# A change to a kernel

A Trainium2 kernel in raw Bass. Each change is traced through the code before it is run; then its result is given, and at the end why.

## The inputs

From the reference program:

~~~python
kernel_name = 'mk_flamingo_gated_d2_seqx_r8_975eb1'
~~~

The reference program's inputs, by name, type and shape:

~~~text
x: float32 [8, 128, 128]
ctx_1024: float32 [8, 128, 128]
g_xattn: float32 [2]
g_ffn: float32 [2]
L0_xattn_w_q: float32 [128, 128]
L0_xattn_b_q: float32 [128]
L0_xattn_w_k: float32 [128, 128]
L0_xattn_b_k: float32 [128]
L0_xattn_w_v: float32 [128, 128]
L0_xattn_b_v: float32 [128]
L0_xattn_w_o: float32 [128, 128]
L0_xattn_b_o: float32 [128]
L0_ffn_w_gate: float32 [512, 128]
L0_ffn_w_up: float32 [512, 128]
L0_ffn_w_down: float32 [128, 512]
L1_xattn_Wq: float32 [128, 128]
L1_xattn_bq: float32 [128]
L1_xattn_Wk: float32 [128, 128]
L1_xattn_bk: float32 [128]
L1_xattn_Wv: float32 [128, 128]
L1_xattn_bv: float32 [128]
L1_xattn_Wo: float32 [128, 128]
L1_xattn_bo: float32 [128]
L1_ffn_Wg: float32 [16, 128]
L1_ffn_We_gate: float32 [16, 64, 128]
L1_ffn_We_up: float32 [16, 64, 128]
L1_ffn_We_down: float32 [16, 128, 64]
L1_ffn_Ws_gate: float32 [256, 128]
L1_ffn_Ws_up: float32 [256, 128]
L1_ffn_Ws_down: float32 [128, 256]
L1_ffn_Wsg: float32 [1, 128]
~~~

## The kernel

This version passes the check below. Parts that the changes do not touch are left out, as marked.

~~~python
from contextlib import ExitStack
import numpy as np
import concourse.bass as bass
from concourse import mybir
F32 = mybir.dt.float32
BF16 = mybir.dt.bfloat16
ALU = mybir.AluOpType
ACT = mybir.ActivationFunctionType
AX = mybir.AxisListType
B, S, D = 8, 128, 128
H, DK = 16, 8
NG, NJ = 8, 2
# ... lines 13 to 17 left out
INNER = 512
KEYS = 8
HALF = 4
NE, HID, SHARED = 16, 64, 256
NR = NE + 1
# ... lines 23 to 28 left out
A_WQ, A_WK, A_WV, A_WO, A_ID, A_BO, A_BV = (128 * k for k in range(7))
A_BQ, A_BK, A_GX, A_GF = 896, 897, 898, 900
A_COLS = 902
L_WQ, L_WK, L_WV, L_WO, L_SEES, L_BO, L_BQ = (128 * k for k in range(7))
L_BK, L_BV = 896, 897
L_COLS = 898
def build(nc, x, ctxT, aw, fw, lw, sel, ew, out):
    es = ExitStack()
    with es:
        def sb(name, shape, dt=F32):
            return es.enter_context(nc.sbuf_tensor(name, shape, dt))
        def sem(name):
            return es.enter_context(nc.semaphore(name))
        bank = [es.enter_context(nc.psum_tensor(f"bank{i}", [128, 512], F32)) for i in range(8)]
        x_all = sb("x_all", [128, B * D])
        cT = sb("cT", [128, B * S])
# ... lines 45 to 49 left out
        lws = sb("lws", [128, L_COLS])
        sels = sb("sels", [3 * NR, NC * 128], BF16)
        ews = sb("ews", [128, NC * 3 * 128 + NR])
        tg = sb("tg", [128, 4])
        stats = sb("stats", [128, B * 6])
        mv = sb("mv", [128, B * 2])
        ve = sb("ve", [128, B])
        mhalf = sb("mhalf", [128, B])
        rstd = sb("rstd", [128, B])
        ident = a[:, A_ID:A_ID + 128]
        values = sb("values", [128, B * D])
        vm = sb("vm", [128, VH + VH + 128])
        W = HALF * 128
# ... lines 63 to 65 left out
        rest1 = sb("rest1", [128, 4, W])
        parts = sb("parts", [128, 4, 3, W], BF16)
        qx = sb("qx", [128, NG, B * S], BF16)
        kx = sb("kx", [128, NG, NJ, B * S], BF16)
        mx = sb("mx", [128, NB, 4])
        sx = sb("sx", [128, NB, W])
        pr = sb("pr", [128, NB, W])
# ... lines 73 to 78 stand in the diff
        fabs = sb("fabs", [128, 3])
        fmean = sb("fmean", [128, 3])
# ... lines 81 to 84 left out
        fq = sb("fq", [128, 3, INNER], BF16)
# ... lines 86 to 91 left out
        f_xqT = sb("f_xqT", [128, B * S], BF16)
        f_sil = kxf[:, 2 * B * D:3 * B * D].rearrange("p (u n) -> p u n", u=2)
        f_h = kxf[:, 3 * B * D:4 * B * D].rearrange("p (u n) -> p u n", u=2)
        f_ah = sb("f_ah", [128, 2, 4])
        f_ht = kxf[:, 4 * B * D:5 * B * D].rearrange("p (u n) -> p u n", u=2)
        f_hq = sb("f_hq", [128, 2, INNER], BF16)
        f_hqT = sb("f_hqT", [128, 2, INNER], BF16)
        kb, vb = xn, xnT
        kq = sb("kq", [128, 2, W])
        vo = sb("vo", [128, 2, W])
        n3, nT3 = full[:, 0:2, :], full[:, 2:4, :]
        s3 = rest1[:, 2:4, :]
        p3, pT3 = sx[:, 0:2, :], sx[:, 2:4, :]
        pn3 = pr[:, 0:2, :]
        m3 = sb("m3", [128, 2, HALF * H])
        l3 = sb("l3", [128, 2, HALF * H])
        n4 = sb("n4", [128, 2, W])
        nT4 = sb("nT4", [128, 2, W])
# ... lines 110 to 119 left out
        wt = sb("wt", [128, B, NR])
        whi = sb("whi", [128, B, 3, NR], BF16)
        wr1 = sb("wr1", [128, B, NR])
        wr2 = sb("wr2", [128, B, NR])
        wT = sb("wT", [3 * NR, B * S], BF16)
        e_sil = full[:, 0:2, :]
# ... lines 126 to 132 stand in the diff
            f_xstep f_deqr f_xqr f_xqTp f_xqTs f_gp f_up f_silr f_hr f_hstep f_htr f_hqr f_hTp f_hTs f_yp f_res
            k3p k3s v3p v3s kqp kqs vop vos n3r t3p t3s s3p m3r s3r p3r l3r r3r pn3r pt3p pt3s y3p x3r
            n4r t4p t4s lgp lgs r_top r_two r_rest r_chosen r_le r_ex r_exc r_den r_rden r_wt r_split wTp wTs
            e_Gp e_gp e_up e_silr e_tr e_hr e_yp e_res""".split()
        sm = {n: sem(n) for n in names}
        block = es.enter_context(nc.Block())
        def diagonal(u, half):
            at = u * VH + 64 * half
# ... lines 141 to 147 stand in the diff
        def _(sp):
            sp.dma_start(x_all[:, :], x).then_inc(sm["ld_x"], 16)
            sp.dma_start(a[:, :], aw).then_inc(sm["ld_a"], 16)
            sp.dma_start(fws[:, :], fw).then_inc(sm["ld_f"], 16)
            for s in range(2):
                sp.wait_ge(sm["kx_zero1" if s else "kx_zero"], 1)
                for part, done in enumerate(("p_hi", "p_mid", "p_lo")):
                    sp.wait_ge(sm[done], 2 * s + 1)
# ... lines 156 to 165 left out
        def _(pool):
# ... lines 167 to 174 left out
            nc.gpsimd.memset(mhalf[:, :], -0.5).then_inc(sm["const_ok"], 1)
            nc.gpsimd.memset(top2[:, :, :], 3e38).then_inc(sm["const_ok"], 1)
# ... lines 177 to 187 stand in the diff
            pool.wait_ge(sm["vm_zero"], 1)
            for u in range(2):
                nc.gpsimd.memset(diagonal(u, 1 - u), 1.0).then_inc(sm["vm_ok"], 1)
            def pack_queries(s):
                for part, done in enumerate(("p_hi", "p_mid", "p_lo")):
                    pool.wait_ge(sm[done], 2 * s + 2)
# ... lines 194 to 205 left out
            for m in range(3):
                nc.gpsimd.tensor_scalar(fq32[:, bass.ts(m, INNER)], fws[:, bass.ts(m, INNER)], fscale[:, m:m + 1],
                                        MAGIC, ALU.mult, ALU.add).then_inc(sm["w_r32"], 1)
# ... lines 209 to 211 left out
                                        ALU.subtract, ALU.min).then_inc(sm["w_clipd"], 1)
            for m in range(3):
# ... lines 214 to 229 stand in the diff
            act.dma_start(cT[:, 0:W], ctxT[:, 0:W]).then_inc(sm["ld_c"], 16)
            act.dma_start(cT[:, W:2 * W], ctxT[:, W:2 * W]).then_inc(sm["ld_c"], 16)
            act.dma_start(lws[:, :], lw).then_inc(sm["ld_l"], 16)
            act.dma_start(sels[:, :], sel).then_inc(sm["ld_s"], 16)
            act.wait_ge(sm["ld_a"], 16)
            nc.scalar.activation(tg[:, :], a[:, A_GX:A_GX + 4], ACT.Tanh).then_inc(sm["gates_ok"], 1)
            act.wait_ge(sm["gates_ok"], 1)
            nc.scalar.activation(gbo[:, :], a[:, A_BO:A_BO + D], ACT.Copy, scale=tg[:, 0:1]).then_inc(sm["gbo_ok"], 1)
            def project_copy(m):
                bias = a[:, A_BQ:A_BQ + 1] if m % 2 else a[:, A_BK:A_BK + 1]
# ... lines 240 to 267 left out
            def attn(n, first, last):
                def pT_copy(j):
                    act.wait_ge(sm["a_T"], 4 * n + j + 1)
                    if not first or j >= 2:
                        act.wait_ge(sm["a_PV"], 4 * n + j - 1)
                    nc.scalar.activation(pT[:, j % 2, :], bank[4 + j % 2][:, :], ACT.Copy).then_inc(sm["a_Ts"], 1)
                pT_copy(0)
                exp(n, 3, first)
                pT_copy(1)
                masked_values(n, 1, first)
                if not last:
                    exp(n + 1, 0)
                pT_copy(2)
                if not last:
                    exp(n + 1, 1)
                pT_copy(3)
                sums_copy(n, 0)
                if not last:
                    masked_values(n + 1, 0)
                    exp(n + 1, 2)
                sums_copy(n, 1)
# ... lines 289 to 293 left out
            attn(0, True, False)
            with act.Fori(1, B - 1) as n:
                attn(n, False, False)
# ... lines 297 to 303 stand in the diff
                nc.scalar.activation(f_sil[:, u, :], bank[1 + u][:, :], ACT.Silu,
                                     scale=f_deq[:, 0, bass.ds(n, 1)]).then_inc(sm["f_silr"], 1)
            def hidden_scale(n, u):
                act.wait_ge(sm["f_hstep"], STEPS2 * n + 3)
                nc.scalar.activation(f_ht[:, u, :], f_h[:, u, :], ACT.Identity,
                                     scale=f_ah[:, u, 2:3]).then_inc(sm["f_htr"], 1)
            def hT_copy(n, u):
# ... lines 311 to 354 stand in the diff
                nc.scalar.activation(ex[:, s * HALF:(s + 1) * HALF, :], le[:, s * HALF:(s + 1) * HALF, :],
                                     ACT.Exp).then_inc(sm["r_ex"], 1)
            def wT_copy(s):
# ... lines 358 to 374 stand in the diff
                    act.wait_ge(sm["e_tr"], k - 1)
# ... lines 376 to 399 stand in the diff
            V.memset(kx[:, :, :, 0:W].bitcast(F32), 0.0).then_inc(sm["kx_zero"], 1)
# ... lines 401 to 407 stand in the diff
                for b in range(HALF):
                    last = normalize(xn[:, s, b * D:(b + 1) * D], HALF * s + b)
                last.then_inc(sm["a_xn"], 1)
# ... lines 411 to 439 left out
            V.tensor_tensor(fdown[:, :], fclip[:, 2:3], tg[:, 2:3], ALU.mult).then_inc(sm["w_deq"], 1)
            def heads_out(n):
# ... lines 442 to 444 left out
                for u in range(2):
                    V.tensor_tensor(oT[64 * u:64 * u + 64, :], bank[6 + u][64 * u:64 * u + 64, 0:S],
                                    rl[64 * u:64 * u + 64, :], ALU.mult).then_inc(sm["a_on"], 1)
            def residual(n):
# ... lines 449 to 458 stand in the diff
                                    ALU.max).then_inc(sm["a_mx"], 1)
                def sub(j):
                    dve.wait_ge(sm["a_mx"], 4 * n + j + 1)
                    if before:
                        dve.wait_ge(sm["a_exp"], 4 * n + j - 3)
                    V.tensor_tensor(sx[:, j, :].rearrange("p (h k) -> p h k", h=4),
                                    bank[j][:, :].rearrange("p (h k) -> p h k", h=4),
                                    mx[:, j, :].unsqueeze(2).to_broadcast([128, 4, S]),
                                    ALU.subtract).then_inc(sm["a_sub"], 1)
                top(0)
                sub(0)
                top(1)
                sub(1)
                top(2)
                if before2:
# ... lines 474 to 480 stand in the diff
                    heads_out(n - 1)
# ... lines 482 to 492 stand in the diff
                    last = normalize(f_xn[:, b * D:(b + 1) * D], b)
                last.then_inc(sm["f_xstep"], 1)
            def x_quantize(s):
                hs = slice(s * HALF, (s + 1) * HALF)
                at = lambda k: XSTEPS * s + k
                cols = lambda t: t[:, s * W:(s + 1) * W]
                seqs = lambda t: cols(t).rearrange("p (b d) -> p b d", d=D)
                dve.wait_ge(sm["f_xstep"], at(1))
                V.tensor_reduce(f_a[:, 0, hs], seqs(f_xn), AX.X, ALU.max,
                                apply_absolute_value=True).then_inc(sm["f_xstep"], 1)
                dve.wait_ge(sm["f_xstep"], at(2))
                V.tensor_scalar(f_a[:, 1, hs], f_a[:, 0, hs], QMIN, 1.0 / 127.0, ALU.max, ALU.mult)\
                    .then_inc(sm["f_xstep"], 1)
                dve.wait_ge(sm["f_xstep"], at(3))
                V.reciprocal(f_a[:, 2, hs], f_a[:, 1, hs]).then_inc(sm["f_xstep"], 1)
                V.tensor_scalar(f_deq[:, 0, hs], f_a[:, 1, hs], fclip[:, 0:1], None, ALU.mult).then_inc(sm["f_deqr"], 1)
                V.tensor_scalar(f_deq[:, 1, hs], f_a[:, 1, hs], fclip[:, 1:2], None, ALU.mult).then_inc(sm["f_deqr"], 1)
                dve.wait_ge(sm["f_xstep"], at(4))
                V.tensor_tensor(seqs(f_t), seqs(f_xn), f_a[:, 2, hs].unsqueeze(2).to_broadcast([128, HALF, D]),
                                ALU.mult).then_inc(sm["f_xstep"], 1)
# ... lines 513 to 531 stand in the diff
                V.tensor_scalar(f_hq[:, u, :], f_ht[:, u, :], MAGIC, MAGIC,
# ... lines 533 to 543 stand in the diff
                dve.wait_ge(sm["f_silr"], n + 1)
                V.scalar_tensor_tensor(f_h[:, u, :], bank[3 + u][:, :], f_deq[:, 1, bass.ds(n, 1)], f_sil[:, u, :],
                                       ALU.mult, ALU.mult).then_inc(sm["f_hr"], 1)
                dve.wait_ge(sm["f_hr"], n + 1)
                V.tensor_reduce(f_ah[:, u, 0:1], f_h[:, u, :], AX.X, ALU.max,
                                apply_absolute_value=True).then_inc(sm["f_hstep"], 1)
                dve.wait_ge(sm["f_hstep"], at(1))
                V.tensor_scalar(f_ah[:, u, 1:2], f_ah[:, u, 0:1], QMIN, 1.0 / 127.0, ALU.max, ALU.mult)\
                    .then_inc(sm["f_hstep"], 1)
                if before:
                    hidden_round(n - 1, 1 - u)
                dve.wait_ge(sm["f_hstep"], at(2))
                V.reciprocal(f_ah[:, u, 2:3], f_ah[:, u, 1:2]).then_inc(sm["f_hstep"], 1)
                if before2:
                    ffn_residual(n - 2, u)
# ... lines 559 to 572 stand in the diff
                    last = normalize(dst[:, s, b * D:(b + 1) * D], HALF * s + b)
                last.then_inc(sm[done], 1)
# ... lines 575 to 585 stand in the diff
                dve.wait_ge(sm["p3r"], s + 1)
                V.tensor_reduce(m3[:, s, :].rearrange("p (b h) -> p b h", h=H),
                                p3[:, s, :].rearrange("p (b j h) -> p b h j", b=HALF, h=H), AX.X,
                                ALU.add).then_inc(sm["l3r"], 1)
                dve.wait_ge(sm["l3r"], s + 1)
                V.reciprocal(l3[:, s, :], m3[:, s, :]).then_inc(sm["r3r"], 1)
                dve.wait_ge(sm["r3r"], s + 1)
                V.tensor_tensor(pn3[:, s, :].rearrange("p (b j h) -> p b j h", b=HALF, h=H),
                                p3[:, s, :].rearrange("p (b j h) -> p b j h", b=HALF, h=H),
                                l3[:, s, :].rearrange("p (b h) -> p b h", h=H).unsqueeze(2)
                                .to_broadcast([128, HALF, KEYS, H]), ALU.mult).then_inc(sm["pn3r"], 1)
            def residual3(s):
# ... lines 598 to 607 stand in the diff
                dve.wait_ge(sm["const_ok"], 3)
                dve.wait_ge(sm["lgs"], s + 1)
                for b in range(s * HALF, (s + 1) * HALF):
                    V.max(top8[:, b, :], lg[:, b, 0:NE]).then_inc(sm["r_top"], 1)
                V.tensor_scalar(le[:, hs, NE:NR], lg[:, hs, NE:NR], -1.0, None, ALU.mult).then_inc(sm["r_le"], 1)
                dve.wait_ge(sm["r_top"], HALF * (s + 1))
                V.tensor_tensor(le[:, hs, 0:NE], lg[:, hs, 0:NE], top8[:, hs, 0:1].to_broadcast([128, HALF, NE]),
# ... lines 615 to 622 left out
            def router_weights(s):
                hs = slice(s * HALF, (s + 1) * HALF)
# ... lines 625 to 633 left out
                V.tensor_tensor(wt[:, hs, 0:NE], exc[:, hs, 0:NE], rden[:, hs, 0:1].to_broadcast([128, HALF, NE]),
                                ALU.mult).then_inc(sm["r_wt"], 1)
                V.tensor_copy(wt[:, hs, NE:NR], rden[:, hs, 1:2]).then_inc(sm["r_wt"], 1)
                dve.wait_ge(sm["r_wt"], 2 * s + 2)
                V.tensor_copy(whi[:, hs, 0, :], wt[:, hs, :]).then_inc(sm["r_split"], 1)
                dve.wait_ge(sm["r_split"], 4 * s + 1)
                V.tensor_tensor(wr1[:, hs, :], wt[:, hs, :], whi[:, hs, 0, :], ALU.subtract).then_inc(sm["r_split"], 1)
                dve.wait_ge(sm["r_split"], 4 * s + 2)
# ... lines 642 to 665 stand in the diff
                dve.wait_ge(sm["e_yp"], NC * (s + 1))
                xs = x_all[:, s * W:(s + 1) * W]
                V.scalar_tensor_tensor(xs, bank[6 + s][:, :], tg[:, 3:4], xs, ALU.mult, ALU.add)\
                    .then_inc(sm["e_res"], 1)
            for k in range(2 * NC):
# ... lines 671 to 673 left out
                V.tensor_tensor(e_t[:, u, :], e_sil[:, u, :], bank[2 + u][:, :], ALU.mult).then_inc(sm["e_tr"], 1)
                dve.wait_ge(sm["e_tr"], k + 1)
                dve.wait_ge(sm["e_Gp"], k + 1)
                if k >= 2:
# ... lines 678 to 687 stand in the diff
            moe_residual(1)
        @block.tensor
        def _(pe):
            mm = nc.tensor.matmul
# ... lines 692 to 694 left out
            def q_proj(s):
                pe.wait_ge(sm["a_xn"], s + 1)
                for b in range(HALF):
                    last = nc.tensor.transpose(bank[6 + s][:, b * S:(b + 1) * S], xn[:, s, b * D:(b + 1) * D], ident)
# ... lines 699 to 709 left out
            for s in range(2):
                for b in range(HALF):
                    last = mm(bank[4 + s][:, b * D:(b + 1) * D], cT[:, (HALF * s + b) * S:(HALF * s + b + 1) * S],
# ... lines 713 to 720 left out
            def score(n, j, first):
# ... lines 722 to 727 left out
                for t in range(2):
                    last = mm(bank[j][:, t * 2 * S:(t + 1) * 2 * S], qx[:, 2 * j + t, bass.ts(n, S)],
                              kx[:, 2 * j + t, :, bass.ts(n, S)], start=False, stop=(t == 1))
                last.then_inc(sm["a_S"], 1)
            def attn(n, first, last_one):
# ... lines 733 to 735 left out
                def transposes(j):
# ... lines 737 to 739 left out
                    for g in range(4):
                        last = nc.tensor.transpose(bank[4 + j % 2][:, g * S:(g + 1) * S],
                                                   pr[:, j, g * S:(g + 1) * S], ident)
                    last.then_inc(sm["a_T"], 1)
                def pv(j):
# ... lines 745 to 753 left out
                    for g in range(4):
                        h = 4 * j + g
                        last = mm(bank[6 + u][:, 0:S], vm[:, h * 128:(h + 1) * 128], pT[:, j % 2, g * S:(g + 1) * S],
# ... lines 757 to 779 left out
            attn(0, True, False)
            with pe.Fori(1, HALF - 1) as n:
                attn(n, False, False)
            pe.wait_ge(sm["packed_k1"], 16 * 16)
            pe.wait_ge(sm["packed_q1"], 16 * 8)
# ... lines 785 to 886 stand in the diff
            def expert(c):
                return [ews[:, (3 * c + m) * 128:(3 * c + m + 1) * 128] for m in range(3)]
            def hidden_proj(k):
# ... lines 890 to 892 left out
                mm(bank[u][:, :], expert(c)[0], nT4[:, s, :], start=True, stop=True).then_inc(sm["e_gp"], 1)
# ... lines 894 to 896 left out
            def spread_weights(k):
# ... lines 898 to 901 left out
                mm(bank[4 + u][:, :], sels[:, c * 128:(c + 1) * 128], wT[:, s * W:(s + 1) * W],
                   start=True, stop=True).then_inc(sm["e_Gp"], 1)
            def down_proj(k):
                s, c, u = k // NC, k % NC, k % 2
                pe.wait_ge(sm["e_hr"], k + 1)
                for b in range(HALF):
# ... lines 908 to 929 stand in the diff
            for k in range(2 * NC):
                if k + 1 < 2 * NC:
# ... lines 932 to 942 stand in the diff
    import ml_dtypes
# ... lines 944 to 971 left out
    down = down_chunks(np.concatenate([i["L1_ffn_We_down"].transpose(1, 0, 2).reshape(D, NE * HID),
# ... lines 973 to 984 left out
~~~

## The check

Each version is built for the chip and then run in the instruction-level simulator with its race detector on. The run must end, and the outputs must be finite and agree with the reference within bounds. A version can fail by a data race, a semaphore race, a deadlock, NaN or inf, wrong values, a read of memory that it has not written, or a refusal by the build. The simulator fills memory that was never written with NaN and refuses most reads of bytes that still belong to an earlier tile.

## Change 1, to the kernel above

~~~diff
--- before.py
+++ after.py
@@ -73,6 +73,7 @@
         pT = sb("pT", [128, 2, W])
         gbo = sb("gbo", [128, D])
         gbo3 = sb("gbo3", [128, D])
+        table = sb("table", [128, 2])
         lsum = sb("lsum", [128, S])
         rl = sb("rl", [128, S])
         oT = sb("oT", [128, S])
@@ -126,7 +127,7 @@
         e_t = full[:, 2:4, :]
         e_h = rest1[:, 0:2, :]
         names = """ld_x ld_c ld_a ld_f ld_l ld_s ld_e stored ident_ok const_ok gates_ok v_proj v_ok
-            ln_stats ln_mv ln_ve ln_rstd
+            ln_stats0 ln_stats1 ln_mv0 ln_mv1 ln_ve0 ln_ve1 ln_rstd0 ln_rstd1
             a_xn a_xT a_xTs p_proj p_full p_hi p_r1 p_mid p_lo kx_zero kx_zero1 packed_q0 packed_q1 packed_k0 packed_k1
             gbo_ok gbo3_ok x_bo x_bo3 vm_zero vm_ok a_vm a_S a_mx a_sub a_exp a_T a_Ts a_PV a_ls a_rl a_on a_y a_res
             w_abs w_sum w_mean w_clip w_scale w_deq w_r32 w_clipd w_q
@@ -141,7 +142,6 @@
             return vm[:, at:at + 8 * DIAG].rearrange("p (h e) -> p h e", e=DIAG)[:, :, 0:DK]
         def tok(t, n, w=128):
             return t[:, bass.ts(n, w)]
-        X4_CHUNK, LOGITS_CHUNK, PICK_CHUNK, EXP_CHUNK, WEIGHT_CHUNK, TRANSPOSE_CHUNK = 1, 2, 3, 4, 5, 7
         XSTEPS = 5
         STEPS2 = 4
         @block.sync
@@ -177,11 +177,11 @@
             pool.wait_ge(sm["const_ok"], 3)
             def rstd_of(r, s):
                 hs = slice(s * HALF, (s + 1) * HALF)
-                pool.wait_ge(sm["ln_mv"], HALF * (2 * r + s + 1))
+                pool.wait_ge(sm[f"ln_mv{s}"], HALF * (r + 1))
                 nc.gpsimd.tensor_scalar(ve[:, hs], mv[:, :].rearrange("p (b t) -> p b t", t=2)[:, hs, 1], EPS, None,
-                                        ALU.add).then_inc(sm["ln_ve"], 1)
-                pool.wait_ge(sm["ln_ve"], 2 * r + s + 1)
-                nc.gpsimd.tensor_tensor(rstd[:, hs], ve[:, hs], mhalf[:, hs], ALU.pow).then_inc(sm["ln_rstd"], 1)
+                                        ALU.add).then_inc(sm[f"ln_ve{s}"], 1)
+                pool.wait_ge(sm[f"ln_ve{s}"], r + 1)
+                nc.gpsimd.tensor_tensor(rstd[:, hs], ve[:, hs], mhalf[:, hs], ALU.pow).then_inc(sm[f"ln_rstd{s}"], 1)
             nc.gpsimd.memset(vm[:, :], 0.0).then_inc(sm["vm_zero"], 1)
             rstd_of(0, 0)
             rstd_of(0, 1)
@@ -214,16 +214,17 @@
                 pool.wait_ge(sm["w_clipd"], m + 1)
                 nc.gpsimd.tensor_scalar(fq[:, m, :], fq32[:, bass.ts(m, INNER)], -1.0, None,
                                         ALU.max).then_inc(sm["w_q"], 1)
-            for r in range(1, 3):
-                for s in range(2):
-                    rstd_of(r, s)
+            rstd_of(1, 0)
+            rstd_of(1, 1)
             pool.wait_ge(sm["gbo3_ok"], 1)
-            for s in range(2):
+            def bias_into_x(s):
                 pool.wait_ge(sm["n3r"], s + 1)
                 xs = x_all[:, s * W:(s + 1) * W].rearrange("p (b d) -> p b d", d=D)
                 nc.gpsimd.tensor_tensor(xs, xs, gbo3[:, :].unsqueeze(1).to_broadcast([128, HALF, D]),
                                         ALU.add).then_inc(sm["x_bo3"], 1)
             for s in range(2):
+                rstd_of(2, s)
+                bias_into_x(s)
                 rstd_of(3, s)
         @block.scalar
         def _(act):
@@ -297,7 +298,7 @@
             attn(B - 1, False, True)
             def xqT_copy(s):
                 act.wait_ge(sm["f_xqTp"], s + 1)
-                nc.scalar.activation(f_xqT[:, s * W:(s + 1) * W], bank[0][:, :].bitcast(BF16)[:, s * W:(s + 1) * W],
+                nc.scalar.activation(f_xqT[:, s * W:(s + 1) * W], bank[5][:, :].bitcast(BF16)[:, 0:W],
                                      ACT.Copy).then_inc(sm["f_xqTs"], 1)
             def silu(n, u):
                 act.wait_ge(sm["f_gp"], n + 1)
@@ -311,44 +312,28 @@
                 act.wait_ge(sm["f_hTp"], n + 1)
                 nc.scalar.activation(f_hqT[:, u, :], bank[5][:, :].bitcast(BF16)[:, 0:INNER],
                                      ACT.Copy).then_inc(sm["f_hTs"], 1)
-            def ffn(n, u, first, last):
-                if not last:
-                    silu(n + 1, 1 - u)
-                hidden_scale(n, u)
-                if not first:
-                    hT_copy(n - 1, 1 - u)
-            for s in range(2):
+            def kq_copy(s):
                 act.wait_ge(sm["kqp"], s + 1)
-                nc.scalar.activation(kq[:, s, :], bank[s][:, :], ACT.Copy).then_inc(sm["kqs"], 1)
+                nc.scalar.activation(kq[:, s, :], bank[0][:, :], ACT.Copy).then_inc(sm["kqs"], 1)
+            def vo_copy(s):
                 act.wait_ge(sm["vop"], s + 1)
-                nc.scalar.activation(vo[:, s, :], bank[2 + s][:, :], ACT.Copy).then_inc(sm["vos"], 1)
-            xqT_copy(0)
-            act.wait_ge(sm["f_deqr"], 2)
-            silu(0, 0)
-            ffn(0, 0, True, False)
-            ffn(1, 1, False, False)
-            xqT_copy(1)
-            act.wait_ge(sm["f_deqr"], 4)
-            with act.Fori(1, B // 2 - 1) as i:
-                ffn(2 * i, 0, False, False)
-                ffn(2 * i + 1, 1, False, False)
-            ffn(B - 2, 0, False, False)
+                nc.scalar.activation(vo[:, s, :], bank[0][:, :], ACT.Copy).then_inc(sm["vos"], 1)
             def xT3_copy(s):
                 act.wait_ge(sm["t3p"], s + 1)
-                nc.scalar.activation(nT3[:, s, :], bank[s][:, :], ACT.Copy).then_inc(sm["t3s"], 1)
+                nc.scalar.activation(nT3[:, s, :], bank[7][:, :], ACT.Copy).then_inc(sm["t3s"], 1)
             def exp3(s):
                 act.wait_ge(sm["s3r"], s + 1)
                 nc.scalar.activation(p3[:, s, :], s3[:, s, :], ACT.Exp, scale=SCALE).then_inc(sm["p3r"], 1)
             def pT3_copy(s):
                 act.wait_ge(sm["pt3p"], s + 1)
-                nc.scalar.activation(pT3[:, s, :], bank[s][:, :], ACT.Copy).then_inc(sm["pt3s"], 1)
+                nc.scalar.activation(pT3[:, s, :], bank[7][:, :], ACT.Copy).then_inc(sm["pt3s"], 1)
             def xT4_copy(s):
                 act.wait_ge(sm["t4p"], s + 1)
-                nc.scalar.activation(nT4[:, s, :], bank[7 * s][:, :], ACT.Copy).then_inc(sm["t4s"], 1)
+                nc.scalar.activation(nT4[:, s, :], bank[5 + 2 * s][:, :], ACT.Copy).then_inc(sm["t4s"], 1)
             def logits_copy(s):
                 act.wait_ge(sm["lgp"], s + 1)
                 nc.scalar.activation(lg[:, s * HALF:(s + 1) * HALF, :],
-                                     bank[4 + 3 * s][:, 0:HALF * NR].rearrange("p (b e) -> p b e", e=NR),
+                                     bank[5 + 2 * s][:, 0:HALF * NR].rearrange("p (b e) -> p b e", e=NR),
                                      ACT.Copy).then_inc(sm["lgs"], 1)
             def router_exp(s):
                 act.wait_ge(sm["r_le"], 2 * s + 2)
@@ -358,17 +343,46 @@
                 act.wait_ge(sm["wTp"], s + 1)
                 nc.scalar.activation(wT[:, s * W:(s + 1) * W], bank[5 + 2 * s][:, :].bitcast(BF16)[0:3 * NR, 0:W],
                                      ACT.Copy).then_inc(sm["wTs"], 1)
+            nc.scalar.activation(table[:, 0:1], tg[:, 0:1], ACT.Silu)
+            xqT_copy(0)
+            act.wait_ge(sm["f_deqr"], 2)
+            silu(0, 0)
+            silu(1, 1)
+            hidden_scale(0, 0)
+            kq_copy(0)
+            silu(2, 0)
+            hidden_scale(1, 1)
+            hT_copy(0, 0)
+            vo_copy(0)
+            silu(3, 1)
+            hidden_scale(2, 0)
+            hT_copy(1, 1)
+            kq_copy(1)
+            hidden_scale(3, 1)
+            hT_copy(2, 0)
+            vo_copy(1)
+            hT_copy(3, 1)
+            xqT_copy(1)
+            act.wait_ge(sm["f_deqr"], 4)
+            silu(4, 0)
+            silu(5, 1)
+            hidden_scale(4, 0)
             xT3_copy(0)
-            ffn(B - 1, 1, False, True)
-            hT_copy(B - 1, 1)
+            silu(6, 0)
+            hidden_scale(5, 1)
+            hT_copy(4, 0)
+            silu(7, 1)
             exp3(0)
-            xT3_copy(1)
+            hidden_scale(6, 0)
+            hT_copy(5, 1)
             pT3_copy(0)
-            exp3(1)
-            pT3_copy(1)
+            hidden_scale(7, 1)
+            hT_copy(6, 0)
+            hT_copy(7, 1)
             xT4_copy(0)
             logits_copy(0)
             router_exp(0)
+            xT3_copy(1)
             for k in range(2 * NC):
                 act.wait_ge(sm["e_gp"], k + 1)
                 if k >= 2:
@@ -376,24 +390,28 @@
                 nc.scalar.activation(e_sil[:, k % 2, :], bank[k % 2][:, :], ACT.Silu).then_inc(sm["e_silr"], 1)
                 if k == 0:
                     wT_copy(0)
-                if k == X4_CHUNK:
+                elif k == 1:
+                    exp3(1)
+                elif k == 3:
+                    pT3_copy(1)
+                elif k == 6:
                     xT4_copy(1)
-                if k == LOGITS_CHUNK:
+                elif k == 7:
                     logits_copy(1)
-                if k == EXP_CHUNK:
+                elif k == 8:
                     router_exp(1)
-                if k == TRANSPOSE_CHUNK:
+                elif k == 9:
                     wT_copy(1)
         @block.vector
         def _(dve):
             V = nc.vector
             def aggregate(r, s):
-                dve.wait_ge(sm["ln_stats"], HALF * (2 * r + s + 1))
+                dve.wait_ge(sm[f"ln_stats{s}"], HALF * (r + 1))
                 for b in range(s * HALF, (s + 1) * HALF):
-                    V.bn_aggr(mv[:, 2 * b:2 * b + 2], stats[:, 6 * b:6 * b + 6]).then_inc(sm["ln_mv"], 1)
+                    V.bn_aggr(mv[:, 2 * b:2 * b + 2], stats[:, 6 * b:6 * b + 6]).then_inc(sm[f"ln_mv{s}"], 1)
             def wait_rstd(r, s):
-                dve.wait_ge(sm["ln_mv"], HALF * (2 * r + s + 1))
-                dve.wait_ge(sm["ln_rstd"], 2 * r + s + 1)
+                dve.wait_ge(sm[f"ln_mv{s}"], HALF * (r + 1))
+                dve.wait_ge(sm[f"ln_rstd{s}"], r + 1)
             def normalize(dst, n):
                 return V.tensor_scalar(dst, tok(x_all, n), mv[:, bass.ds(2 * n, 1)], rstd[:, bass.ds(n, 1)],
                                        ALU.subtract, ALU.mult)
@@ -401,7 +419,7 @@
             dve.wait_ge(sm["ld_x"], 16)
             for s in range(2):
                 for b in range(s * HALF, (s + 1) * HALF):
-                    V.bn_stats(stats[:, 6 * b:6 * b + 6], x_all[:, b * D:(b + 1) * D]).then_inc(sm["ln_stats"], 1)
+                    V.bn_stats(stats[:, 6 * b:6 * b + 6], x_all[:, b * D:(b + 1) * D]).then_inc(sm[f"ln_stats{s}"], 1)
                 aggregate(0, s)
             def normalize_half(s):
                 wait_rstd(0, s)
@@ -449,10 +467,10 @@
                 dve.wait_ge(sm["a_y"], n + 1)
                 V.scalar_tensor_tensor(tok(x_all, n), bank[7][:, S:2 * S], tg[:, 0:1], tok(x_all, n),
                                        ALU.mult, ALU.add).then_inc(sm["a_res"], 1)
-            def layer_stats(n):
+            def layer_stats(n, s):
                 dve.wait_ge(sm["a_res"], n + 1)
-                V.bn_stats(tok(stats, n, 6), tok(x_all, n)).then_inc(sm["ln_stats"], 1)
-            def attn(n, before, before2):
+                V.bn_stats(tok(stats, n, 6), tok(x_all, n)).then_inc(sm[f"ln_stats{s}"], 1)
+            def attn(n, before, before2, half=0):
                 def top(j):
                     dve.wait_ge(sm["a_S"], 4 * n + j + 1)
                     V.tensor_reduce(mx[:, j, :], bank[j][:, :].rearrange("p (h k) -> p h k", h=4), AX.X,
@@ -474,7 +492,7 @@
                     residual(n - 2)
                 sub(2)
                 if before2:
-                    layer_stats(n - 2)
+                    layer_stats(n - 2, half)
                 top(3)
                 sub(3)
                 if before:
@@ -482,11 +500,13 @@
             dve.wait_ge(sm["x_bo"], 1)
             attn(0, False, False)
             attn(1, True, False)
-            with dve.Fori(2, B) as n:
-                attn(n, True, True)
+            with dve.Fori(2, HALF + 2) as n:
+                attn(n, True, True, 0)
+            with dve.Fori(HALF + 2, B) as n:
+                attn(n, True, True, 1)
             aggregate(1, 0)
             residual(B - 2)
-            layer_stats(B - 2)
+            layer_stats(B - 2, 1)
             def x_normalize(s):
                 wait_rstd(1, s)
                 for b in range(s * HALF, (s + 1) * HALF):
@@ -513,19 +533,10 @@
                 dve.wait_ge(sm["f_xstep"], at(5))
                 V.tensor_scalar(cols(f_xq), cols(f_t), MAGIC, MAGIC, ALU.add, ALU.subtract).then_inc(sm["f_xqr"], 1)
             x_normalize(0)
-            dve.wait_ge(sm["ld_l"], 16)
-            for s in range(2):
-                for p, done, b, product, bias in (("k3p", "k3s", 0, kb, L_BK), ("v3p", "v3s", 2, vb, L_BV)):
-                    dve.wait_ge(sm[p], s + 1)
-                    V.scalar_tensor_tensor(product[:, s, :].rearrange("p (b t) -> p b t", b=HALF),
-                                           bank[b + s][:, :].rearrange("p (b t) -> p b t", b=HALF),
-                                           lws[:, bias:bias + 1],
-                                           lws[:, L_SEES:L_SEES + S].unsqueeze(1).to_broadcast([128, HALF, S]),
-                                           ALU.add, ALU.mult).then_inc(sm[done], 1)
+            x_quantize(0)
             heads_out(B - 1)
-            x_quantize(0)
             residual(B - 1)
-            layer_stats(B - 1)
+            layer_stats(B - 1, 1)
             aggregate(1, 1)
             def hidden_round(n, u):
                 dve.wait_ge(sm["f_htr"], n + 1)
@@ -533,11 +544,11 @@
                                 ALU.add, ALU.subtract).then_inc(sm["f_hqr"], 1)
             def ffn_residual(n, u):
                 dve.wait_ge(sm["f_yp"], n + 1)
-                V.scalar_tensor_tensor(tok(x_all, n), bank[6 + u][:, 0:D], f_ah[:, u, 3:4], tok(x_all, n),
+                V.scalar_tensor_tensor(tok(x_all, n), bank[6 if n >= HALF else 6 + u][:, 0:D], f_ah[:, u, 3:4], tok(x_all, n),
                                        ALU.mult, ALU.add).then_inc(sm["f_res"], 1)
             def ffn_stats(n):
                 dve.wait_ge(sm["f_res"], n + 1)
-                V.bn_stats(tok(stats, n, 6), tok(x_all, n)).then_inc(sm["ln_stats"], 1)
+                V.bn_stats(tok(stats, n, 6), tok(x_all, n)).then_inc(sm[f"ln_stats{n // HALF}"], 1)
             def ffn(n, u, before, before2):
                 at = lambda k: STEPS2 * n + k
                 dve.wait_ge(sm["f_up"], n + 1)
@@ -559,14 +570,16 @@
                 if before2:
                     ffn_stats(n - 2)
                 V.tensor_scalar(f_ah[:, u, 3:4], f_ah[:, u, 1:2], fdown[:, 0:1], None, ALU.mult).then_inc(sm["f_hstep"], 1)
-            dve.wait_ge(sm["w_deq"], 1)
-            ffn(0, 0, False, False)
-            ffn(1, 1, True, False)
-            x_normalize(1)
-            x_quantize(1)
-            with dve.Fori(1, B // 2 - 1) as i:
-                ffn(2 * i, 0, True, True)
-                ffn(2 * i + 1, 1, True, True)
+            def keys(s):
+                masked(s, "k3p", "k3s", kb, L_BK)
+            def values3(s):
+                masked(s, "v3p", "v3s", vb, L_BV)
+            def masked(s, projected, done, product, bias):
+                dve.wait_ge(sm[projected], s + 1)
+                V.scalar_tensor_tensor(product[:, s, :].rearrange("p (b t) -> p b t", b=HALF),
+                                       bank[0][:, :].rearrange("p (b t) -> p b t", b=HALF), lws[:, bias:bias + 1],
+                                       lws[:, L_SEES:L_SEES + S].unsqueeze(1).to_broadcast([128, HALF, S]),
+                                       ALU.add, ALU.mult).then_inc(sm[done], 1)
             def layer1_normalize(r, dst, s, done):
                 wait_rstd(r, s)
                 for b in range(HALF):
@@ -575,11 +588,11 @@
             def softmax3_args(s):
                 dve.wait_ge(sm["s3p"], s + 1)
                 V.tensor_reduce(m3[:, s, :].rearrange("p (b h) -> p b h", h=H),
-                                bank[2 + s][:, :].rearrange("p (b j h) -> p b h j", b=HALF, h=H), AX.X,
+                                bank[7 * s][:, :].rearrange("p (b j h) -> p b h j", b=HALF, h=H), AX.X,
                                 ALU.max).then_inc(sm["m3r"], 1)
                 dve.wait_ge(sm["m3r"], s + 1)
                 V.tensor_tensor(s3[:, s, :].rearrange("p (b j h) -> p b j h", b=HALF, h=H),
-                                bank[2 + s][:, :].rearrange("p (b j h) -> p b j h", b=HALF, h=H),
+                                bank[7 * s][:, :].rearrange("p (b j h) -> p b j h", b=HALF, h=H),
                                 m3[:, s, :].rearrange("p (b h) -> p b h", h=H).unsqueeze(2)
                                 .to_broadcast([128, HALF, KEYS, H]), ALU.subtract).then_inc(sm["s3r"], 1)
             def softmax3_normalize(s):
@@ -598,10 +611,10 @@
                 dve.wait_ge(sm["y3p"], s + 1)
                 dve.wait_ge(sm["x_bo3"], s + 1)
                 xs = x_all[:, s * W:(s + 1) * W]
-                V.scalar_tensor_tensor(xs, bank[6 + s][:, :], tg[:, 1:2], xs, ALU.mult, ALU.add).then_inc(sm["x3r"], 1)
+                V.scalar_tensor_tensor(xs, bank[7][:, :], tg[:, 1:2], xs, ALU.mult, ALU.add).then_inc(sm["x3r"], 1)
                 dve.wait_ge(sm["x3r"], s + 1)
                 for b in range(s * HALF, (s + 1) * HALF):
-                    V.bn_stats(stats[:, 6 * b:6 * b + 6], x_all[:, b * D:(b + 1) * D]).then_inc(sm["ln_stats"], 1)
+                    V.bn_stats(stats[:, 6 * b:6 * b + 6], x_all[:, b * D:(b + 1) * D]).then_inc(sm[f"ln_stats{s}"], 1)
                 aggregate(3, s)
             def router_pick(s):
                 hs = slice(s * HALF, (s + 1) * HALF)
@@ -642,24 +655,42 @@
                 V.tensor_copy(whi[:, hs, 1, :], wr1[:, hs, :]).then_inc(sm["r_split"], 1)
                 dve.wait_ge(sm["r_split"], 4 * s + 3)
                 V.tensor_tensor(whi[:, hs, 2, :], wr1[:, hs, :], whi[:, hs, 1, :], ALU.subtract).then_inc(sm["r_split"], 1)
+            dve.wait_ge(sm["w_deq"], 1)
+            dve.wait_ge(sm["ld_l"], 16)
+            ffn(0, 0, False, False)
+            keys(0)
+            ffn(1, 1, True, False)
+            values3(0)
+            ffn(2, 0, True, True)
+            keys(1)
+            ffn(3, 1, True, True)
+            hidden_round(3, 1)
+            values3(1)
+            x_normalize(1)
+            dve.wait_ge(sm["f_hstep"], STEPS2 * HALF)
+            ffn_residual(2, 0)
+            ffn_stats(2)
+            x_quantize(1)
+            ffn_residual(3, 1)
+            ffn_stats(3)
             aggregate(2, 0)
-            ffn(B - 2, 0, True, True)
+            ffn(4, 0, False, False)
             layer1_normalize(2, n3, 0, "n3r")
-            ffn(B - 1, 1, True, True)
-            hidden_round(B - 1, 1)
+            ffn(5, 1, True, False)
+            softmax3_args(0)
+            ffn(6, 0, True, True)
+            softmax3_normalize(0)
+            ffn(7, 1, True, True)
+            residual3(0)
+            hidden_round(7, 1)
             dve.wait_ge(sm["f_hstep"], STEPS2 * B)
-            for n in (B - 2, B - 1):
-                ffn_residual(n, n % 2)
-                ffn_stats(n)
+            ffn_residual(6, 0)
+            ffn_stats(6)
+            layer1_normalize(3, n4, 0, "n4r")
+            ffn_residual(7, 1)
+            ffn_stats(7)
             aggregate(2, 1)
-            softmax3_args(0)
             layer1_normalize(2, n3, 1, "n3r")
-            softmax3_normalize(0)
-            softmax3_args(1)
-            residual3(0)
-            softmax3_normalize(1)
-            layer1_normalize(3, n4, 0, "n4r")
-            residual3(1)
             router_pick(0)
             router_weights(0)
             def moe_residual(s):
@@ -678,10 +709,16 @@
                     dve.wait_ge(sm["e_yp"], k - 1)
                 V.tensor_tensor(e_h[:, u, :], e_t[:, u, :], bank[4 + u][:, :], ALU.mult).then_inc(sm["e_hr"], 1)
                 if k == 0:
+                    softmax3_args(1)
+                elif k == 2:
+                    softmax3_normalize(1)
+                elif k == 4:
+                    residual3(1)
+                elif k == 5:
                     layer1_normalize(3, n4, 1, "n4r")
-                if k == PICK_CHUNK:
+                elif k == 7:
                     router_pick(1)
-                if k == WEIGHT_CHUNK:
+                elif k == 8:
                     router_weights(1)
                 if k == NC:
                     moe_residual(0)
@@ -785,102 +822,96 @@
             with pe.Fori(HALF - 1, B - 1) as n:
                 attn(n, False, False)
             attn(B - 1, False, True)
+            def k3_proj(s):
+                if s == 1:
+                    pe.wait_ge(sm["vos"], 1)
+                mm(bank[0][:, :], lws[:, L_WK:L_WK + D], cT[:, s * W:(s + 1) * W],
+                   start=True, stop=True).then_inc(sm["k3p"], 1)
+            def kq_proj(s):
+                pe.wait_ge(sm["k3s"], s + 1)
+                mm(bank[0][:, :], lws[:, L_WQ:L_WQ + D], kb[:, s, :], start=True, stop=True).then_inc(sm["kqp"], 1)
+            def v3_proj(s):
+                pe.wait_ge(sm["kqs"], s + 1)
+                mm(bank[0][:, :], lws[:, L_WV:L_WV + D], cT[:, s * W:(s + 1) * W],
+                   start=True, stop=True).then_inc(sm["v3p"], 1)
+            def vo_proj(s):
+                pe.wait_ge(sm["v3s"], s + 1)
+                for b in range(HALF):
+                    last = mm(bank[0][:, b * D:(b + 1) * D], vb[:, s, b * S:(b + 1) * S],
+                              lws[:, L_WO:L_WO + D], start=True, stop=True)
+                last.then_inc(sm["vop"], 1)
             pe.wait_ge(sm["ld_l"], 16)
             pe.wait_ge(sm["a_sub"], 4 * B)
-            for s in range(2):
-                mm(bank[s][:, :], lws[:, L_WK:L_WK + D], cT[:, s * W:(s + 1) * W],
-                   start=True, stop=True).then_inc(sm["k3p"], 1)
-                mm(bank[2 + s][:, :], lws[:, L_WV:L_WV + D], cT[:, s * W:(s + 1) * W],
-                   start=True, stop=True).then_inc(sm["v3p"], 1)
-            for s in range(2):
-                pe.wait_ge(sm["k3s"], s + 1)
-                mm(bank[s][:, :], lws[:, L_WQ:L_WQ + D], kb[:, s, :], start=True, stop=True).then_inc(sm["kqp"], 1)
-                pe.wait_ge(sm["v3s"], s + 1)
-                for b in range(HALF):
-                    last = mm(bank[2 + s][:, b * D:(b + 1) * D], vb[:, s, b * S:(b + 1) * S],
-                              lws[:, L_WO:L_WO + D], start=True, stop=True)
-                last.then_inc(sm["vop"], 1)
+            k3_proj(0)
             y_proj(B - 1)
             def xq_transposes(s):
                 pe.wait_ge(sm["f_xqr"], s + 1)
                 for b in range(s * HALF, (s + 1) * HALF):
-                    last = nc.tensor.transpose(bank[0][:, :].bitcast(BF16)[:, b * S:(b + 1) * S],
+                    c = b - s * HALF
+                    last = nc.tensor.transpose(bank[5][:, :].bitcast(BF16)[:, c * S:(c + 1) * S],
                                                f_xq[:, b * D:(b + 1) * D], identb[:, :])
                 last.then_inc(sm["f_xqTp"], 1)
-            pe.wait_ge(sm["kqs"], 2)
-            pe.wait_ge(sm["vos"], 2)
+            pe.wait_ge(sm["a_Ts"], 4 * B)
             xq_transposes(0)
             pe.wait_ge(sm["f_xqTs"], 1)
             pe.wait_ge(sm["w_q"], 3)
-            def gate_up(n, u, first):
-                if not first:
+            def gate_up(n, u):
+                if n >= 2:
                     pe.wait_ge(sm["f_silr"], n - 1)
                     pe.wait_ge(sm["f_hr"], n - 1)
                 mm(bank[1 + u][:, :], f_xqT[:, bass.ts(n, S)], fq[:, 0, :], start=True, stop=True).then_inc(sm["f_gp"], 1)
                 mm(bank[3 + u][:, :], f_xqT[:, bass.ts(n, S)], fq[:, 1, :], start=True, stop=True).then_inc(sm["f_up"], 1)
-            def down(n, u, before, before2):
+            def down(n, u):
                 pe.wait_ge(sm["f_hqr"], n + 1)
-                if before:
+                if n >= 1:
                     pe.wait_ge(sm["f_hTs"], n)
                 for c in range(4):
                     last = nc.tensor.transpose(bank[5][:, :].bitcast(BF16)[:, c * S:(c + 1) * S],
                                                f_hq[:, u, c * 128:(c + 1) * 128], identb[:, :])
                 last.then_inc(sm["f_hTp"], 1)
                 pe.wait_ge(sm["f_hTs"], n + 1)
-                if before2:
+                if n >= HALF:
+                    pe.wait_ge(sm["f_res"], n)
+                elif n >= 2:
                     pe.wait_ge(sm["f_res"], n - 1)
                 for c in range(4):
-                    last = mm(bank[6 + u][:, 0:D], f_hqT[:, u, c * S:(c + 1) * S], fq[:, 2, c * D:(c + 1) * D],
+                    last = mm(bank[6 if n >= HALF else 6 + u][:, 0:D], f_hqT[:, u, c * S:(c + 1) * S], fq[:, 2, c * D:(c + 1) * D],
                               start=(c == 0), stop=(c == 3))
                 last.then_inc(sm["f_yp"], 1)
-            gate_up(0, 0, True)
-            gate_up(1, 1, True)
-            gate_up(2, 0, False)
-            down(0, 0, False, False)
-            xq_transposes(1)
-            gate_up(3, 1, False)
-            down(1, 1, True, False)
-            pe.wait_ge(sm["f_xqTs"], 2)
-            with pe.Fori(1, (B - 4) // 2 + 1) as i:
-                gate_up(2 * i + 2, 0, False)
-                down(2 * i, 0, True, True)
-                gate_up(2 * i + 3, 1, False)
-                down(2 * i + 1, 1, True, True)
             def each(s, f):
                 for b in range(HALF):
                     last = f(b, slice(b * S, (b + 1) * S))
                 return last
             def x3_transposes(s):
                 pe.wait_ge(sm["n3r"], s + 1)
-                each(s, lambda b, c: nc.tensor.transpose(bank[s][:, c], n3[:, s, c], ident)).then_inc(sm["t3p"], 1)
+                each(s, lambda b, c: nc.tensor.transpose(bank[7][:, c], n3[:, s, c], ident)).then_inc(sm["t3p"], 1)
             def scores3_bias(s):
-                mm(bank[2 + s][:, :], lws[:, L_BQ:L_BQ + 128], kb[:, s, :], start=True, stop=False)
+                pe.wait_ge(sm["vos" if s == 0 else "t3s"], 2)
+                mm(bank[7 * s][:, :], lws[:, L_BQ:L_BQ + 128], kb[:, s, :], start=True, stop=False)
             def scores3(s):
                 pe.wait_ge(sm["t3s"], s + 1)
-                each(s, lambda b, c: mm(bank[2 + s][:, c], nT3[:, s, c], kq[:, s, c],
+                each(s, lambda b, c: mm(bank[7 * s][:, c], nT3[:, s, c], kq[:, s, c],
                                         start=False, stop=(b == HALF - 1))).then_inc(sm["s3p"], 1)
             def p3_transposes(s):
                 pe.wait_ge(sm["pn3r"], s + 1)
-                each(s, lambda b, c: nc.tensor.transpose(bank[s][:, c], pn3[:, s, c], ident)).then_inc(sm["pt3p"], 1)
+                each(s, lambda b, c: nc.tensor.transpose(bank[7][:, c], pn3[:, s, c], ident)).then_inc(sm["pt3p"], 1)
             def y3_proj(s):
                 pe.wait_ge(sm["pt3s"], s + 1)
-                each(s, lambda b, c: mm(bank[6 + s][:, c], pT3[:, s, c], vo[:, s, c],
+                each(s, lambda b, c: mm(bank[7][:, c], pT3[:, s, c], vo[:, s, c],
                                         start=True, stop=True)).then_inc(sm["y3p"], 1)
             def x4_transposes(s):
                 pe.wait_ge(sm["n4r"], s + 1)
-                if s == 1:
-                    pe.wait_ge(sm["x3r"], 2)
-                each(s, lambda b, c: nc.tensor.transpose(bank[7 * s][:, c], n4[:, s, c], ident))\
+                pe.wait_ge(sm["x3r"] if s else sm["f_hTs"], 2 if s else B)
+                each(s, lambda b, c: nc.tensor.transpose(bank[5 + 2 * s][:, c], n4[:, s, c], ident))\
                     .then_inc(sm["t4p"], 1)
             def logits(s):
                 pe.wait_ge(sm["t4s"], s + 1)
-                each(s, lambda b, c: mm(bank[4 + 3 * s][:, b * NR:(b + 1) * NR], nT4[:, s, c],
+                each(s, lambda b, c: mm(bank[5 + 2 * s][:, b * NR:(b + 1) * NR], nT4[:, s, c],
                                         ews[:, NC * 3 * 128:NC * 3 * 128 + NR],
                                         start=True, stop=True)).then_inc(sm["lgp"], 1)
             def w_transposes(s):
                 pe.wait_ge(sm["r_split"], 4 * s + 4)
-                if s == 1:
-                    pe.wait_ge(sm["lgs"], 2)
+                pe.wait_ge(sm["lgs"], s + 1)
                 each(s, lambda b, c: nc.tensor.transpose(
                     bank[5 + 2 * s][:, :].bitcast(BF16)[0:3 * NR, c],
                     whi[:, HALF * s + b, :, :].rearrange("p t e -> p (t e)"), identb[:, :])).then_inc(sm["wTp"], 1)
@@ -908,22 +939,44 @@
                     last = mm(bank[6 + s][:, b * D:(b + 1) * D], e_h[:, u, b * S:(b + 1) * S], expert(c)[2],
                               start=(c == 0 and b == 0), stop=(c == NC - 1), skip_group_check=True)
                 last.then_inc(sm["e_yp"], 1)
+            gate_up(0, 0)
+            gate_up(1, 1)
+            gate_up(2, 0)
+            kq_proj(0)
+            v3_proj(0)
+            gate_up(3, 1)
+            down(0, 0)
+            vo_proj(0)
+            k3_proj(1)
+            down(1, 1)
+            kq_proj(1)
+            v3_proj(1)
+            down(2, 0)
+            vo_proj(1)
+            down(3, 1)
+            pe.wait_ge(sm["f_hTs"], HALF)
+            xq_transposes(1)
+            scores3_bias(0)
+            pe.wait_ge(sm["f_xqTs"], 2)
+            gate_up(4, 0)
+            gate_up(5, 1)
             x3_transposes(0)
-            down(B - 2, 0, True, True)
-            down(B - 1, 1, True, True)
-            scores3_bias(0)
+            gate_up(6, 0)
             scores3(0)
-            scores3_bias(1)
-            x3_transposes(1)
+            down(4, 0)
+            gate_up(7, 1)
+            down(5, 1)
             p3_transposes(0)
-            scores3(1)
             y3_proj(0)
-            p3_transposes(1)
+            down(6, 0)
+            down(7, 1)
             x4_transposes(0)
             pe.wait_ge(sm["ld_e"], 16)
             logits(0)
-            y3_proj(1)
+            x3_transposes(1)
             hidden_proj(0)
+            scores3_bias(1)
+            scores3(1)
             w_transposes(0)
             pe.wait_ge(sm["ld_s"], 16)
             spread_weights(0)
@@ -932,11 +985,15 @@
                     hidden_proj(k + 1)
                     spread_weights(k + 1)
                 down_proj(k)
-                if k == X4_CHUNK:
+                if k == 2:
+                    p3_transposes(1)
+                elif k == 3:
+                    y3_proj(1)
+                elif k == 5:
                     x4_transposes(1)
-                if k == LOGITS_CHUNK:
+                elif k == 6:
                     logits(1)
-                if k == TRANSPOSE_CHUNK:
+                elif k == 8:
                     w_transposes(1)
 def kernel(**inputs):
     import concourse.bacc as bacc
~~~

### Trace

1. Hunks in order.
- New SBUF `table` [128,2].
- `ln_*` semaphores split by half; chunk constants removed.
- Pool: `rstd_of` on split semaphores; round 2, bias and round 3 interleaved per half.
- ACT: `xqT_copy` reads bank 5; kq/vo from bank 0; xT3/pT3 from bank 7; xT4 and logits from banks 5/7; a table activation; FFN unrolled; layer 1 half 1 placed inside the MoE loop.
- DVE: split statistics, attention loop split, `keys`/`values3` on bank 0, `ffn_residual` on bank 6 for n>=4, softmax3 on bank `7*s`, new order.
- PE: matching banks, waits and order.

2. Semaphore split. `ln_stats0` gets 4 per round: initial, layer_stats n=0..3, ffn_stats 0..3, residual3(0). The Fori(2,6) handles n-2=0..3 with half 0. Fori(6,8) handles n-2=4,5 with half 1, then B-2 and B-1 follow. `f"ln_stats{n // HALF}"` uses Python ints, because ffn is now unrolled. Sequence `aggregate(1,0)` waits 8 on `ln_stats0`: 4+4. This closes. Could a Pool wait be met by different increments? `ln_mv0` and `ln_rstd0` each have a single issuer in order.

3. WAR on `mv`, `ve`, `rstd`. `aggregate(2,0)` rewrites mv half 0 after Pool's `rstd_of(1,0)`, whose result x_normalize(0) awaited. `rstd_of(2,0)` rewrites `rstd` half 0 after `ln_mv0`>=12, which follows x_normalize(0) on DVE. DVE completion order stands: a wait on aggr increments follows the earlier reads. Half 1: `aggregate(2,1)` follows x_normalize(1). Closes.

4. x_all by Pool. `bias_into_x(0)` waits n3r 1, incremented by the last normalize. Half 0 FFN residuals are complete, since ffn_stats(0..3) waited on them. Pool writes columns 0..511, while DVE residuals 4..7 touch columns 512..1023. `bias_into_x(1)` waits n3r 2; meanwhile residual3(0) waits `x_bo3`>=1. Is there a cycle? Pool order is rstd(2,0), bias0, rstd(3,0), rstd(2,1), bias1, rstd(3,1). `rstd_of(3,0)` needs ln_mv0 16, from aggregate(3,0) in residual3(0), placed before layer1_normalize(2,n3,1), which needs rstd(2,1). Order agrees. residual3(1) at k==4 feeds rstd(3,1), awaited at k==5. Closes.

5. Bank 0 chain in half 0. k3(0) waits a_sub 4B, which covers every DVE bank 0 read. keys(0) reads it; kq_proj(0) waits k3s 1; kq_copy(0); v3_proj(0) waits kqs 1; values3(0); vo_proj(0) waits v3s 1; vo_copy(0); k3_proj(1) waits vos 1; the second round repeats. scores3_bias(0) waits vos 2. Later, hidden_proj(0) writes bank 0; its wait lines are left out, beyond its data input. softmax3_args(0) reads bank 0 before residual3(0), which precedes n4r 1, which x4_transposes(0) waits for. Closes.

6. Banks 1-4 and attention. gate_up(0) writes banks 1 and 3, already read by sub. Does attention's ACT reading cover them? exp reads sx. Banks 1 to 3 close by a_sub 4B. Bank 5 held transposes for attention; `pe.wait_ge(sm["a_Ts"], 4 * B)` precedes xq_transposes(0). Banks 6, 7: down(0) writes bank 6, whose PV results heads_out(B-1) reads; y_proj(B-1) waits for that output. down(1) writes bank 7 [0:128]; residual(B-1) reads bank 7 [128:256] on DVE. DVE issues residual(B-1) before ffn(0), and down(1) waits f_hqr 2, later on DVE than an op waiting for layer_stats's a_res. Closes. ACT's sums_copy reading bank 6/7 precedes rl and heads_out.

7. Bank 5 with down. down(0) transposes wait f_hqr 1; the earlier occupant is xq_transposes(0), f_xqTs 1 waited by PE. down(3) ends with f_hTs 4, then xq_transposes(1) into bank 5 columns 0:512 BF16. down(4) writes bank 5: waits f_hTs>=4 and f_hqr 5, with f_xqTs 2 waited earlier. x4_transposes(0) into bank 5 waits f_hTs 8. logits(0) writes bank 5 after t4s 1. w_transposes(0) waits lgs 1. spread_weights(1) writes bank 5 (4+u) with k=1: wT_copy(0) reads bank 5, and spread_weights(0) must wait wTs 1 for its operand. Closes through the data need; its line is in a left-out range.

8. Bank 6 for n>=4. down(4): f_res>=4 means residual 0..3 done. DVE does ffn_residual(2), (3) before ffn(4). down(5) waits f_res 5: ffn_residual(4). Where is it issued? ffn(6,before2) does residual(4), after `hidden_round(5)` in the same call. PE's down(5): f_hqr 6 comes from hidden_round(5) in ffn(6), then f_res 5 from the same ffn(6). But PE order before ffn(6): gate_up(6), scores3(0), down(4), gate_up(7), down(5). gate_up(7) waits f_silr 6, f_hr 6: available after ffn(5). f_yp 5 from down(4) needs hidden_round(4) in ffn(5). Closes. down(6) waits f_res 6: residual(5) is in ffn(7), needing down(5). down(7) waits f_res 7: `ffn_residual(6,0)` is after hidden_round(7), before which nothing needs down(7). Closes.

9. Bank 7 in half 0 layer 1. x3_transposes(0) writes bank 7, formerly down(3)'s output; n3r 1 follows ffn_residual(3) completion by aggregate. xT3_copy, then p3_transposes(0) after pn3r 1 (t3s 1 was waited in scores3), then y3_proj waits pt3s 1 and overwrites bank 7; residual3(0) reads. x3_transposes(1) waits n3r 2, later on DVE than aggregate(3,0), which waited for x3r 1 through statistics. scores3_bias(1) waits t3s 2, then writes bank 7; DVE softmax3_args(1) reads; p3_transposes(1) waits pn3r 2; y3, residual3(1), x4_transposes(1) waits x3r 2. MoE down_proj uses bank `6+s`; s=1 begins at k=8 under `k // NC`. NC's line is left out; HALF-related widths, NE*HID+SHARED=1280=10*128 give NC=10. So bank 7 is free until k=10. w_transposes(1) at k==8 in bank 7 is copied by ACT at k=9. down_proj(10) follows spread_weights(10) needing wTs 2. Closes. s=0 writes bank 6, formerly down(7), which aggregate(2,1) finished.

10. Deadlock check, FFN first half. PE: gate_up(2) waits f_silr 1, f_hr 1: ffn(0). kq_proj(0) needs k3s 1: DVE keys(0) next. ACT: silu0, silu1, hidden_scale(0) waits f_hstep 3, then kq_copy(0). v3_proj(0) waits kqs 1. gate_up(3) needs f_hr 2: ffn(1). down(0) needs f_hqr 1, in ffn(1). DVE values3(0) follows. ACT silu(2), hidden_scale(1), hT_copy(0), vo_copy(0): vo_proj(0) is after down(0). k3_proj(1). DVE ffn(2) needs f_up 3 (issued), residual(0) needs down(0). down(1) needs f_hqr 2, in ffn(2). ACT silu(3), hidden_scale(2), hT_copy(1), kq_copy(1). DVE keys(1), ffn(3): residual(1). PE v3_proj(1), down(2): f_hqr 3 in ffn(3), f_res 1. hidden_round(3), values3(1). hT_copy(2), vo_copy(1): vo_proj(1) after down(2). down(3) waits f_res 2: yes. Closes.

11. f_hstep counts. ffn(3) ends at 16; hidden_scale waits 4n+3. `ffn_residual` reads `f_ah[...,3:4]`; the explicit wait 16 precedes ffn_residual(2), (3). f_ah u=0 is rewritten after residual(2) read it: ffn_stats(2) waits f_res 3 on DVE in between. Closes. f_t and f_deq half 1 are written before silu(4), with f_deqr 4. ffn's `bass.ds(n,1)` with int n is legal.

12. Deadlock second half. ACT: silu4, silu5, hidden_scale(4), xT3_copy(0), silu6. PE: gate_up 4, 5, x3_transposes(0), gate_up(6), scores3(0). DVE: ffn(4), normalize, ffn(5), softmax3_args(0), ffn(6). gate_up(6) waits f_hr 5. ACT hidden_scale(5), hT_copy(4), silu(7), exp3(0). silu(7) needs gate_up(7), which follows down(4), which needs hT_copy(4): earlier. ffn(6): residual(4). softmax3_normalize(0) waits p3r 1: exp3(0) is before hidden_scale(6). pT3_copy(0) needs p3_transposes(0) after down(5). y3_proj(0) needs it. ffn(7), residual3(0) fine. hidden_scale(7) is after pT3_copy(0); ffn(7) calls hidden_round(6) needing hidden_scale(6), before. Closes.

13. SBUF aliases. `p3` is sx, `pn3` is pr, both free after attention. `n3 = full[:, 0:2]`, `nT3 = full[:, 2:4]`, while `e_sil = full[:, 0:2, :]` and `e_t = full[:, 2:4, :]`. Now layer 1 half 1 runs within the MoE loop. n3[:,1] is full[:,1]; e_sil[:,1] is full[:,1], written by ACT at k=1. x3_transposes(1) reads n3[:,1]; xT3_copy(1) on ACT waits t3p 2 before the loop, so the read is done. nT3[:,1] is full[:,3], written by xT3_copy(1), read by scores3(1); e_t[:,1] is full[:,3], written by DVE at k=1. At k==0 DVE runs softmax3_args(1), waiting s3p 2 first. Closes. e_t[:,0] over nT3[:,0]: scores3(0) long done.

14. e_h = rest1[:,0:2], s3 = rest1[:,2:4]: disjoint. kb/vb = xn/xnT; are they still in use by `f_xn` or others? scores3_bias(1) now reads kb late. The MoE uses full, rest1, nT4; f_sil, f_h and f_ht lie in kxf, whose start columns are printed from 2*B*D; f_xn, f_t, f_xq lines are left out. x_quantize(1) writes f_t, f_xq while kb/vb/kq/vo are live; before the change x_quantize(1) also ran with kb live until scores3_bias. Values vb[1] is read by vo_proj(1), before also. kb timing versus x_normalize(0): keys(0) now follows it where before it also did; x_quantize(0) formerly came after the projections. Those allocations decide nothing visible.

15. MoE-phase deadlock. PE before the loop: x3_transposes(1) needs n3r 2, fine; scores3(1) needs t3s 2: ACT's xT3_copy(1) follows router_exp(0), needing r_le from router_pick(0) after layer1_normalize; logits(0) precedes. Closes. w_transposes(0) needs router_weights(0). ACT k=1: silu(1) then exp3(1), needing s3r 2 at DVE k=0. DVE k=2 normalizes: p3r 2. PE k=2 p3_transposes(1) after down_proj(2); DVE e_h(2) precedes it. ACT k=3 silu(3) needs hidden_proj(3), issued at PE k=2 before p3_transposes. DVE k=3 needs silu 3, then PE k=3 down_proj(3), y3_proj needs pT3_copy at ACT k=3: fine. DVE k=4 residual3(1). DVE k=4 needs spread_weights(4), issued at PE k=3 before y3. PE k=5: x4 needs n4r 2 at DVE k=5. ACT k=6 copy; PE k=6 logits; ACT k=7; DVE k=7 pick; DVE 7 needs hidden_proj(7), issued at PE 6. ACT 8 exp needs pick at DVE 7. DVE 8 needs silu(8), before exp. PE 8 w_transposes needs DVE 8 weights; ACT 9 wT_copy. hidden_proj(10) at PE k=9 needs t4s 2: done. Closes.

16. Table activation. It reads tg[:,0:1], ordered by gates_ok. It writes `table` with no `.then_inc`; nothing reads it. `table` itself is 8 bytes per partition, small. A race detector needs a second access; none exists. `table` column 0 only. Closes.

17. PSUM accumulation. scores3_bias(0) opens bank 0 with start over the whole bank, and x3_transposes(0) plus gate_up run on other banks before scores3(0). The Trainium skill's PSUM page says clearing is confined to one bank, so the open group survives. scores3_bias(1) opens bank 7; scores3(1) follows at once. Closes.

18. Weighing. No fault appears in banks, order or counts. The riskiest new access is full[:,3] shared by nT3 and e_t, closed by `dve.wait_ge(sm["s3p"], s + 1)` in softmax3_args(1) at k==0. Left-out aliases of f_xn, f_t and f_xq remain the residual risk. Forecast: passes.

Verdict before the run: it passes the check (chance of passing: 77 in 100).

### Result

The version passed the check.

## Why change 1 passed

A near version read memory that it had not written, or went out of bounds:

~~~text
RuntimeError: Attempt to read data for sbuf tensor f_xqT (id: 51) accessed memory that's uninitialized
~~~

From that version to this one:

~~~diff
--- before.py
+++ after.py
@@ -852,4 +852,8 @@
                                                f_xq[:, b * D:(b + 1) * D], identb[:, :])
                 last.then_inc(sm["f_xqTp"], 1)
+            pe.wait_ge(sm["a_Ts"], 4 * B)
+            xq_transposes(0)
+            pe.wait_ge(sm["f_xqTs"], 1)
+            pe.wait_ge(sm["w_q"], 3)
             def gate_up(n, u):
                 if n >= 2:
~~~

The weakest point is the first FFN matmul. `gate_up(0, 0)` reads `f_xqT[:, bass.ts(n, S)]`, and for n below 2 it has no wait of its own. Its guarantee is the block before it: `xq_transposes(0)` fills bank 5 and raises `f_xqTp`; ACT's `xqT_copy(0)` waits for that, writes `f_xqT` and raises `f_xqTs`; `pe.wait_ge(sm["f_xqTs"], 1)` then holds PE. `pe.wait_ge(sm["a_Ts"], 4 * B)` clears the attention copies out of bank 5 first, and `pe.wait_ge(sm["w_q"], 3)` covers the weights `fq`.

The near version lacks these four lines. PE then reaches `gate_up(0, 0)` with no transposes issued. The first `f_xqTp` increment could come only from `xq_transposes(1)`, later on the same PE stream, so no copy can have written `f_xqT`. The message names exactly that tensor as uninitialized. The rule, taken from the message and the check, is that a matmul's read of an operand in never-written SBUF is refused.

For some of the reused banks, the printed waits order a bank's last read before its next write, for example `vos` before `k3_proj(1)`, `k3s` before `kq_proj` and `x3r` before `x4_transposes(1)`.

On a chip. No chip run of this version is shown, and a pass in the simulator leaves that open.

The trace in hindsight. The forecast was right. Step 7 comes nearest to the deciding line, noting "f_xqTs 1 waited by PE", but only for reuse of bank 5; no step asks who writes `f_xqT` before `gate_up(0, 0)`.

Step 8 is false in "PE order before ffn(6)" listing down(5): `down(5)` waits `f_hqr` 6, which `hidden_round(5)` raises inside `ffn(6)`.

Step 9 is false in "s=1 begins at k=8": with its own count of 1280 / 128 = 10 chunks, `k // NC` first becomes 1 at k=10, as the same step then uses.

Steps 5, 7, 9 and 14 rest on left-out lines: the waits of `hidden_proj` and `spread_weights`, the value of `NC`, and the allocations of `f_xn`, `f_t` and `f_xq`. The pass settles those doubts for the simulator only.

To carry over. When projections are reordered around unrolled FFN calls whose early trips have no guard, check for the first `gate_up` that the transposes, the copy into its operand and the wait on that copy all precede it.
